# Shorter per-sample control tail: sigmoid exponential taken straight from PSUM, reordered threshold products, smaller peak subset

A Trainium2 kernel in raw Bass, reviewed for correctness before it was run.

## The reference

~~~python
import numpy as np
import jax
import jax.numpy as jnp
def _softmax(x, axis=-1):
    return jax.nn.softmax(x, axis=axis)
def _gelu(x):
    return jax.nn.gelu(x, approximate=True)
def _silu(x):
    return jax.nn.silu(x)
def _sigmoid(x):
    return jax.nn.sigmoid(x)
def _layernorm(x, axis=-1, eps=1e-5):
    m = jnp.mean(x, axis=axis, keepdims=True)
    v = jnp.var(x, axis=axis, keepdims=True)
    return (x - m) / jnp.sqrt(v + eps)
def _scatter_add(tgt, idx, src, axis=0):
    return tgt.at[idx].add(src)
def _segment_sum(src, seg, n):
    return jax.ops.segment_sum(src, seg, n)
kernel_name = 'mk_conv_preact_d1_conv_nchw512_abde29'
def setup_inputs(seed: int = 0):
    np.random.seed(seed)
    _w = jnp.asarray
    def _rec_inputs():
        import jax
        import jax.numpy as jnp
        _gk = jax.random.key(seed)
        x = -8.268e-05 + 0.9999 * jax.random.normal(jax.random.fold_in(_gk, 1), (32, 512, 56, 56), jnp.float32)
        return x
    x = _rec_inputs()
    def _L0_conv_setup():
        import jax, jax.numpy as jnp
        import numpy as np
        B, C, H, W = (32, 512, 56, 56)
        key = jax.random.key(seed)
        k1, k2, k3 = jax.random.split(key, 3)
        x = jax.random.normal(k1, (B, C, H, W), dtype=jnp.float32)
        scale = 1.0 / np.sqrt(C)
        W1 = jax.random.normal(k2, (C, C), dtype=jnp.float32) * scale
        W3 = jax.random.normal(k3, (C, C), dtype=jnp.float32) * scale
        return {'x': x, 'W1': W1, 'W3': W3}
    _L0_conv_all = _L0_conv_setup()
    _L0_conv_in = {k: v for k, v in _L0_conv_all.items() if k in ('W1', 'W3', )}
    del _L0_conv_all
    return {
        "x": x,
        "L0_conv_W1": _L0_conv_in["W1"],
        "L0_conv_W3": _L0_conv_in["W3"],
    }
def reference(x, L0_conv_W1, L0_conv_W3):
    import jax
    import jax.numpy as jnp
    def _L0_conv_ref(x, W1, W3):
        import jax, jax.numpy as jnp
        import numpy as np
        B, C, H, W = (32, 512, 56, 56)
        x = jax.nn.relu(x)
        avg_region = jnp.mean(x, axis=(2, 3), keepdims=True)
        peak_region = jnp.max(x, axis=(2, 3), keepdims=True)
        x = jnp.where(peak_region - avg_region < 0.5, 0.0, x)
        cmax = jnp.max(x, axis=1, keepdims=True)
        cmean = jnp.mean(x, axis=1, keepdims=True)
        bb = 1.0 - jnp.exp(-jnp.abs(cmax - cmean))
        x = bb * x
        x_max = jnp.max(x, axis=(2, 3), keepdims=True)
        pooled = jnp.mean(x, axis=(2, 3))
        control1 = jax.nn.sigmoid(pooled @ W1.T)[:, :, None, None]
        control3 = jax.nn.relu(pooled @ W3.T)
        control3 = jnp.where(control3 < 1.0, 1.2, control3)[:, :, None, None]
        thres = control1 * control3 * x_max
        return jnp.where(x < thres, 0.0, x)
    def _gn(v, G=32, eps=1e-5):
        B_, C_, H_, W_ = v.shape
        g = v.reshape(B_, G, C_ // G, H_, W_)
        m = jnp.mean(g, axis=(2, 3, 4), keepdims=True)
        s = jnp.var(g, axis=(2, 3, 4), keepdims=True)
        return ((g - m) / jnp.sqrt(s + eps)).reshape(v.shape)
    def _ln_c(v, eps=1e-6):
        m = jnp.mean(v, axis=1, keepdims=True)
        s = jnp.var(v, axis=1, keepdims=True)
        return (v - m) / jnp.sqrt(s + eps)
    def _ln_t(v, eps=1e-5):
        m = jnp.mean(v, axis=-1, keepdims=True)
        s = jnp.var(v, axis=-1, keepdims=True)
        return (v - m) / jnp.sqrt(s + eps)
    def _to_tokens(v):
        B_, C_, H_, W_ = v.shape
        return v.reshape(B_, C_, H_ * W_).transpose(0, 2, 1)
    def _from_tokens(t, like):
        B_, C_, H_, W_ = like.shape
        return t.transpose(0, 2, 1).reshape(B_, C_, H_, W_)
    x = x + _L0_conv_ref(_gn(x), L0_conv_W1, L0_conv_W3)
    return x
_drawn_inputs = setup_inputs
def setup_inputs(seed=0):
    import zlib
    import numpy as np
    out = dict(_drawn_inputs(seed))
    spreads = {}
    factors = {'L0_conv_W3': 7.162}
    for name, (base, spread) in spreads.items():
        noise = np.random.default_rng([zlib.crc32(name.encode()), seed]).standard_normal(out[name].shape)
        drawn = base * np.exp(spread * noise) if base else spread * noise
        out[name] = jnp.asarray(drawn.astype(out[name].dtype))
    for name, factor in factors.items():
        out[name] = (out[name] * factor).astype(out[name].dtype)
    return out
~~~

## The kernel before

This version passed the check below.

~~~python
from contextlib import ExitStack
import concourse.bass as bass
from concourse import mybir
F32 = mybir.dt.float32
BF16 = mybir.dt.bfloat16
I32 = mybir.dt.int32
ALU = mybir.AluOpType
ACT = mybir.ActivationFunctionType
AX = mybir.AxisListType
P = 128
GROUPS = 32
GN_EPS = 1e-5
PEAK_MARGIN = 0.5
CONTROL_FLOOR = 1.0
CONTROL_DEFAULT = 1.2
CHUNK = 392
BLOCK = 98
SUBSET = 128
BN_CHUNK = 448
SHARED = 1
RELOAD_LAG = 1
class Sample:
    def __init__(self, i, parity):
        self.i, self.parity = i, parity
    def count(self, per_sample, upto):
        return self.i * (2 * per_sample) + (self.parity * per_sample + upto)
    def slot_count(self, upto):
        return self.i * 16 + 16 * upto
    def next(self):
        return Sample(self.i, 1) if self.parity == 0 else Sample(self.i + 1, 0)
class Steps:
    def __init__(self, eng, sem, sample, per_sample):
        self.eng, self.sem, self.sample, self.per_sample = eng, sem, sample, per_sample
        self.done = 0
    def step(self, ins):
        self.done += 1
        ins.then_inc(self.sem, 1)
    def wait(self, back=0):
        self.eng.wait_ge(self.sem, self.sample.count(self.per_sample, self.done - back))
def gated_sparsifier(nc, x, w1, w3, out):
    B, C, H, W = x.shape
    HW = H * W
    T = C // P
    TA = T - SHARED
    Q = HW // CHUNK
    J = CHUNK // BLOCK
    NBLK = Q * J
    BANKS = Q // 4
    NG = 4
    GC = Q // NG
    GPIX = GC * CHUNK
    POOLED_GROUPS = [(g, g + 1) for g in range(NG)]
    NPOOL = len(POOLED_GROUPS)
    HALF = HW // 2
    NBN = HW // BN_CHUNK
    PER_GROUP = C // GROUPS
    assert T == 4 and Q == 8 and HW == Q * CHUNK and CHUNK == J * BLOCK and B % 2 == 0
    assert NBN * BN_CHUNK == HW
    x_tiles = x.rearrange("b (t p) h w -> b p t (h w)", p=P)
    out_tiles = out.rearrange("b (t p) h w -> b p t (h w)", p=P)
    with ExitStack() as ctx:
        def sb(name, shape, dt=F32):
            return ctx.enter_context(nc.sbuf_tensor(name, shape, dt))
        def ps(name, shape):
            return ctx.enter_context(nc.psum_tensor(name, shape, F32))
        def sem(name):
            return ctx.enter_context(nc.semaphore(name))
        xs = sb("xs", [P, 2, T, HW])
        rs = sb("rs", [P, SHARED + 2 * TA, HW])
        mx = sb("mx", [P, HW])
        wt = sb("wt", [P, 2, T, C])
        ident = sb("ident", [P, P])
        group_avg = sb("group_avg", [P, P])
        chan_avg = sb("chan_avg", [P, 32])
        ones = sb("ones", [P, 1])
        row_pick = sb("row_pick", [P, 4])
        part_pick = sb("part_pick", [P, 2])
        ident_bf = sb("ident_bf", [P, P], BF16)
        cmean_rows = sb("cmean_rows", [P, BANKS, CHUNK])
        control_sb = cmean_rows[:, :, :].rearrange("p b f -> p (b f)")[:, 0:C]
        half_neg = sb("half_neg", [P, T])
        bnst = sb("bnst", [P, 2, NBN, 6])
        bnag = sb("bnag", [P, 2, 2])
        bnsq = sb("bnsq", [P, 2])
        st = sb("st", [P, 2, T])
        gst = sb("gst", [P, 2, T])
        gsq = sb("gsq", [P, T])
        gvar = sb("gvar", [P, T])
        geps = sb("geps", [P, T])
        rstd = sb("rstd", [P, T])
        mrs = sb("mrs", [P, T])
        shift = sb("shift", [P, T])
        rsum = sb("rsum", [P, T])
        peak = sb("peak", [P, T])
        margin = sb("margin", [P, T])
        least = sb("least", [P, 1])
        fails = sb("fails", [P, 1])
        flag = sb("flag", [1, 1], I32)
        fpeak = sb("fpeak", [P, T])
        fmargin = sb("fmargin", [P, T])
        keep = sb("keep", [P, T])
        cmax = sb("cmax", [P, NBLK])
        diff = sb("diff", [P, NBLK])
        negdiff = sb("negdiff", [P, NBLK])
        expd = sb("expd", [P, NBLK])
        bb = sb("bb", [P, NBLK])
        bb_rest = sb("bb_rest", [P, NBLK])
        bb_parts = sb("bb_parts", [P, 3, NBLK], BF16)
        ymax_parts = sb("ymax_parts", [P, T, NG])
        ymax = sb("ymax", [P, T])
        pooled = sb("pooled", [P, T, NPOOL])
        logits = sb("logits", [P, 2 * T])
        exp_neg = sb("exp_neg", [P, T])
        den = sb("den", [P, T])
        control1 = sb("control1", [P, T])
        c3_high = sb("c3_high", [P, T])
        c3_low = sb("c3_low", [P, T])
        control3 = sb("control3", [P, T])
        control = sb("control", [P, T])
        thres = sb("thres", [P, T])
        ps_pix = ps("ps_pix", [P, 4, 512])
        ps_rows = ps("ps_rows", [P, BANKS, 512])
        ps_small = ps("ps_small", [P, 512])
        ps_group = ps("ps_group", [P, 512])
        ps_cols = ps_small[0:BLOCK, 0:NBLK]
        ps_control = ps_small[:, 64:64 + 2 * T].rearrange("p (m t) -> p m t", t=T)
        ps_count = ps_small[0:1, 128:129]
        def turn_banks(part):
            first = 2 * [0, 1, None, 0][part] if part != 2 else None
            return ps_rows[:, :, :] if part == 2 else ps_pix[:, first:first + 2, :]
        x_loaded = [[[sem(f"x_loaded_{p}_{t}_{h}") for h in range(2)] for t in range(T)] for p in range(2)]
        x_stored = [[[sem(f"x_stored_{p}_{t}_{h}") for h in range(2)] for t in range(T)] for p in range(2)]
        w_loaded = [sem("w1_loaded"), sem("w3_loaded")]
        settled = {e: sem(f"settled_{n}") for n, e in
                   (("pe", nc.tensor), ("dve", nc.vector), ("pool", nc.gpsimd), ("sp", nc.sync))}
        const_step = sem("const_step")
        const_step_pool = sem("const_step_pool")
        mrs_ready = sem("mrs_ready")
        consts_ready = sem("consts_ready")
        ones_ready = sem("ones_ready")
        w_turned = sem("w_turned")
        wt_ready = sem("wt_ready")
        act_step = sem("act_step")
        stats_act = sem("stats_act")
        stats_dve = sem("stats_dve")
        group_sums = sem("group_sums")
        group_copied = sem("group_copied")
        pool_step = sem("pool_step")
        affine_ready = sem("affine_ready")
        relu_done = sem("relu_done")
        fails_ready = sem("fails_ready")
        count_ready = sem("count_ready")
        flag_ready = sem("flag_ready")
        mask_step = sem("mask_step")
        r_final = sem("r_final")
        rows_tried = sem("rows_tried")
        rows_final = sem("rows_final")
        rows_copied = sem("rows_copied")
        cols_ready = sem("cols_ready")
        max_part = sem("max_part")
        turned = sem("turned")
        cmax_part = sem("cmax_part")
        negdiff_ready = sem("negdiff_ready")
        expd_ready = sem("expd_ready")
        bb_ready = sem("bb_ready")
        bb_rows = sem("bb_rows")
        gated = sem("gated")
        pooled_ready = sem("pooled_ready")
        control_rows = sem("control_rows")
        control_copied = sem("control_copied")
        control_ready = sem("control_ready")
        logits_ready = sem("logits_ready")
        exp_neg_ready = sem("exp_neg_ready")
        dve_step = sem("dve_step")
        kept = sem("kept")
        added = sem("added")
        def slot(parity, t):
            return t if t < SHARED else SHARED + TA * parity + (t - SHARED)
        def r_tile(s, t):
            return rs[:, slot(s.parity, t), :]
        ADD_CREDIT = 2 * 2 * T
        def wait_r_slot_free(eng, s, t):
            before = 1 if t < SHARED else 2
            eng.wait_ge(added, s.count(2 * T, ADD_CREDIT - 2 * T * before + 2 * (t + 1)))
        def wait_added(eng, s, t, h):
            eng.wait_ge(added, s.count(2 * T, ADD_CREDIT + 2 * t + h + 1))
        STATS_DVE = [1, 2]
        STATS_ACT = [0, 3]
        RELU_ORDER = [1, 2, 3, 0]
        def wait_loaded(eng, s, t, h):
            eng.wait_ge(x_loaded[s.parity][t][h], s.slot_count(1))
        def each_sample(eng, body):
            with eng.Fori(0, B // 2 - 1) as i:
                for parity in range(2):
                    body(Sample(i, parity), True, True)
            for parity in range(2):
                body(Sample(B // 2 - 1, parity), parity == 0, False)
        def settle(eng):
            eng.sem_inc(settled[eng], 1)
        block = ctx.enter_context(nc.Block())
        @block.sync
        def _(sp):
            def dram_half(tiles, s, t, h):
                return tiles[bass.ds(s.i * 2 + s.parity, 1), :, t, HALF * h:HALF * (h + 1)
                             ].rearrange("b p f -> (b p) f")
            def load(s, t, h):
                sp.dma_start(xs[:, s.parity, t, HALF * h:HALF * (h + 1)], dram_half(x_tiles, s, t, h)
                             ).then_inc(x_loaded[s.parity][t][h], 16)
            def store(s, t, h):
                wait_added(sp, s, t, h)
                settle(sp)
                sp.dma_start(dram_half(out_tiles, s, t, h), xs[:, s.parity, t, HALF * h:HALF * (h + 1)]
                             ).then_inc(x_stored[s.parity][t][h], 16)
            for t in range(T):
                for h in range(2):
                    load(Sample(0, 0), t, h)
            for m, w in enumerate((w1, w3)):
                sp.dma_start(rs[:, slot(1, SHARED + m), 0:T * C].rearrange("p (k c) -> p k c", k=T),
                             w.rearrange("(k p) c -> p k c", p=P)).then_inc(w_loaded[m], 16)
            for t in range(T):
                for h in range(2):
                    load(Sample(0, 1), t, h)
            def reload(s, t, h):
                sp.wait_ge(x_stored[s.parity][t][h], s.slot_count(1))
                settle(sp)
                load(Sample(s.i + 1, s.parity), t, h)
            def sample(s, _, has_second_next):
                halves = [(t, h) for t in range(T) for h in range(2)]
                for n, (t, h) in enumerate(halves):
                    store(s, t, h)
                    if has_second_next and n >= RELOAD_LAG:
                        reload(s, *halves[n - RELOAD_LAG])
                if has_second_next:
                    for t, h in halves[-RELOAD_LAG:]:
                        reload(s, t, h)
            each_sample(sp, sample)
            for parity in range(2):
                for t in range(T):
                    for h in range(2):
                        sp.wait_ge(x_stored[parity][t][h], 16 * (B // 2))
        @block.tensor
        def _(pe):
            def channel_mean_tile(s, t, last_sem):
                for q in range(Q):
                    b, k = q // 4, q % 4
                    mm = pe.matmul(ps_rows[32 * k:32 * k + 32, b, 0:CHUNK], chan_avg[:, :],
                                   r_tile(s, t)[:, CHUNK * q:CHUNK * (q + 1)],
                                   start=(t == RELU_ORDER[0]), stop=(t == RELU_ORDER[-1]), skip_group_check=True,
                                   tile_position=(0, 32 * k))
                if last_sem is not None:
                    mm.then_inc(last_sem, 1)
            order = RELU_ORDER
            def group_stats(s):
                pe.wait_ge(stats_act, s.count(1, 1))
                pe.wait_ge(stats_dve, s.count(1, 1))
                pe.matmul(ps_group[:, 0:2 * T], group_avg[:, :], st[:, :, :].rearrange("p a t -> p (a t)"),
                          start=True, stop=True).then_inc(group_sums, 1)
            def channel_mean_first(s):
                for n, t in enumerate(order[:-1]):
                    pe.wait_ge(relu_done, s.count(T, n + 1))
                    channel_mean_tile(s, t, None)
            pe.wait_ge(consts_ready, 1)
            pe.wait_ge(ones_ready, 1)
            for m in range(2):
                pe.wait_ge(w_loaded[m], 16)
                for k in range(T):
                    n = T * m + k
                    if n >= 4:
                        pe.wait_ge(wt_ready, n - 3)
                    for c in range(T):
                        mm = pe.transpose(ps_pix[:, n % 4, P * c:P * (c + 1)],
                                          rs[:, slot(1, SHARED + m), C * c + P * k:C * c + P * (k + 1)],
                                          ident[:, :])
                    mm.then_inc(w_turned, 1)
            group_stats(Sample(0, 0))
            channel_mean_first(Sample(0, 0))
            def sample(s, has_next, _):
                pe.wait_ge(fails_ready, s.count(1, 1))
                pe.matmul(ps_count, fails[:, :], ones[:, :], start=True, stop=True).then_inc(count_ready, 1)
                channel_mean_tile(s, order[-1], rows_tried)
                pe.wait_ge(flag_ready, s.count(1, 1))
                settle(pe)
                open_channels = pe.value_load(flag[0:1, 0:1], min_val=0, max_val=P)
                with pe.If(open_channels > 0):
                    pe.wait_ge(r_final, s.count(1, 1))
                    for n, t in enumerate(order):
                        channel_mean_tile(s, t, rows_final if n == T - 1 else None)
                with pe.Else():
                    pe.sem_inc(rows_final, 1)
                for part in range(4):
                    pe.wait_ge(max_part, s.count(4, part + 1))
                    if part == 2:
                        pe.wait_ge(rows_copied, s.count(1, 1))
                    if part == 3:
                        pe.wait_ge(cmax_part, s.count(4, 1))
                    for n in range(8):
                        blk = 8 * part + n
                        mm = pe.transpose(turn_banks(part)[0:BLOCK, n // 4, P * (n % 4):P * (n % 4 + 1)],
                                          mx[:, BLOCK * blk:BLOCK * (blk + 1)], ident[:, :])
                    mm.then_inc(turned, 1)
                for b in range(BANKS):
                    for j in range(J):
                        first = 4 * J * b + j
                        mm = pe.matmul(ps_cols[:, first:first + 3 * J + 1:J],
                                       cmean_rows[:, b, BLOCK * j:BLOCK * (j + 1)], row_pick[:, :],
                                       start=True, stop=True)
                mm.then_inc(cols_ready, 1)
                pe.wait_ge(bb_ready, s.count(1, 1))
                for g in range(NG):
                    if g >= 2:
                        pe.wait_ge(gated, s.count(NG * T, T * (g - 1)))
                    for n in range(GC * J):
                        blk = GC * J * g + n
                        for part in range(3):
                            mm = pe.matmul(ps_pix[:, 2 * (g % 2) + n // J, BLOCK * (n % J):BLOCK * (n % J + 1)],
                                           bb_parts[0:BLOCK, part, blk:blk + 1].to_broadcast([BLOCK, P]),
                                           ident_bf[0:BLOCK, 0:BLOCK], start=(part == 0), stop=(part == 2))
                    mm.then_inc(bb_rows, 1)
                for k in range(T):
                    pe.wait_ge(pooled_ready, s.count(T, k + 1))
                    for m in range(2):
                        first = 32 * (m + 2 * (k % 2))
                        mm = pe.matmul(ps_rows[first:first + NPOOL, 0, :], pooled[:, k, :], wt[:, m, k, :],
                                       start=(k < 2), stop=(k >= T - 2), skip_group_check=True,
                                       tile_position=(0, first))
                mm.then_inc(control_rows, 1)
                pe.wait_ge(control_copied, s.count(1, 1))
                for c in range(T):
                    mm = pe.matmul(ps_control[:, :, c], control_sb[:, P * c:P * (c + 1)], part_pick[:, :],
                                   start=True, stop=True)
                mm.then_inc(control_ready, 1)
                if has_next:
                    group_stats(s.next())
                    channel_mean_first(s.next())
            each_sample(pe, sample)
        @block.scalar
        def _(act):
            def stats_square(s, t):
                steps = Steps(act, act_step, s, 3)
                steps.done = 2 * STATS_ACT.index(t)
                spare = max(t, SHARED)
                for h in range(2):
                    wait_loaded(act, s, t, h)
                wait_r_slot_free(act, s, spare)
                steps.step(act.activation(r_tile(s, spare), xs[:, s.parity, t, :], ACT.Square,
                                          scale=float(HW) ** -0.5, accum_out=st[:, 1, t:t + 1]))
                return steps
            def stats_mean(s, t, steps):
                steps.wait()
                ins = act.activation(r_tile(s, max(t, SHARED)), xs[:, s.parity, t, :], ACT.Identity,
                                     scale=1.0 / HW, accum_out=st[:, 0, t:t + 1])
                if t == STATS_ACT[-1]:
                    ins.then_inc(stats_act, 1)
                else:
                    steps.step(ins)
            def stats(s, t):
                stats_mean(s, t, stats_square(s, t))
            def copy_group(s):
                act.wait_ge(group_sums, s.count(1, 1))
                act.activation(gst[:, :, :].rearrange("p a t -> p (a t)"), ps_group[:, 0:2 * T],
                               ACT.Identity).then_inc(group_copied, 1)
            def relu(s):
                act.wait_ge(affine_ready, s.count(1, 1))
                for t in RELU_ORDER:
                    if t != STATS_ACT[1]:
                        wait_r_slot_free(act, s, t)
                    act.activation(r_tile(s, t), xs[:, s.parity, t, :], ACT.Relu, bias=shift[:, t:t + 1],
                                   scale=rstd[:, t:t + 1], accum_out=rsum[:, t:t + 1]).then_inc(relu_done, 1)
            for t in STATS_ACT:
                stats(Sample(0, 0), t)
            copy_group(Sample(0, 0))
            relu(Sample(0, 0))
            act.wait_ge(wt_ready, 2 * T)
            def sample(s, has_next, _):
                act.wait_ge(rows_tried, s.count(1, 1))
                act.wait_ge(rows_final, s.count(1, 1))
                act.activation(cmean_rows[:, :, :], ps_rows[:, :, 0:CHUNK], ACT.Identity).then_inc(rows_copied, 1)
                if has_next:
                    steps = stats_square(s.next(), STATS_ACT[0])
                act.wait_ge(negdiff_ready, s.count(1, 1))
                act.activation(expd[0:BLOCK, :], negdiff[0:BLOCK, :], ACT.Exp).then_inc(expd_ready, 1)
                if has_next:
                    stats_mean(s.next(), STATS_ACT[0], steps)
                for part, (g0, g1) in enumerate(POOLED_GROUPS):
                    for t in range(T):
                        act.wait_ge(gated, s.count(NG * T, T * (g1 - 1) + t + 1))
                        y = r_tile(s, t)[:, GPIX * g0:GPIX * g1]
                        ins = act.activation(y, y, ACT.Identity, accum_out=pooled[:, t, part:part + 1])
                        if part == NPOOL - 1:
                            ins.then_inc(pooled_ready, 1)
                if has_next:
                    steps = stats_square(s.next(), STATS_ACT[1])
                act.wait_ge(control_rows, s.count(1, 1))
                act.activation(control_sb, ps_rows[:, 0, :], ACT.Identity).then_inc(control_copied, 1)
                act.wait_ge(logits_ready, s.count(1, 1))
                act.activation(exp_neg[:, :], logits[:, 0:T], ACT.Exp, scale=-1.0).then_inc(exp_neg_ready, 1)
                if has_next:
                    stats_mean(s.next(), STATS_ACT[1], steps)
                    copy_group(s.next())
                    relu(s.next())
            each_sample(act, sample)
        @block.vector
        def _(dve):
            MASK_STEPS = 7
            DVE_STEPS = 21
            dve.memset(chan_avg[:, :], 1.0 / C)
            dve.memset(ps_rows[:, 0, :], 0.0)
            dve.memset(half_neg[:, :], -0.5)
            dve.memset(ones[:, :], 1.0).then_inc(ones_ready, 1)
            def bn_chunks(s, t, chunks):
                for c in chunks:
                    ins = dve.bn_stats(bnst[:, t, c, :], xs[:, s.parity, STATS_DVE[t], BN_CHUNK * c:BN_CHUNK * (c + 1)])
                return ins
            def stats_part(s, n):
                per = 2 * NBN
                cut = [0, 1, 5, per]
                for u in range(cut[n], cut[n + 1]):
                    if u % NBN == 0:
                        wait_loaded(dve, s, STATS_DVE[u // NBN], 0)
                    if u % NBN == HALF // BN_CHUNK:
                        wait_loaded(dve, s, STATS_DVE[u // NBN], 1)
                    ins = bn_chunks(s, u // NBN, [u % NBN])
                return ins
            def stats_close(s, steps, ins):
                steps.step(ins)
                steps.wait()
                settle(dve)
                for t in range(2):
                    ins = dve.bn_aggr(bnag[:, t, :], bnst[:, t, :, :].rearrange("p c s -> p (c s)"))
                steps.step(ins)
                steps.wait()
                dve.tensor_copy(st[:, 0, 1:3], bnag[:, :, 0])
                steps.step(dve.tensor_tensor(bnsq[:, :], bnag[:, :, 0], bnag[:, :, 0], ALU.mult))
                steps.wait()
                dve.tensor_tensor(st[:, 1, 1:3], bnsq[:, :], bnag[:, :, 1], ALU.add).then_inc(stats_dve, 1)
            first = Sample(0, 0)
            steps = Steps(dve, const_step, first, 0)
            for n in range(3):
                ins = stats_part(first, n)
            stats_close(first, steps, ins)
            for n in range(2 * T):
                dve.wait_ge(w_turned, n + 1)
                dve.tensor_copy(wt[:, n // T, n % T, :], ps_pix[:, n % 4, :]).then_inc(wt_ready, 1)
            def mask_channels(s):
                masks = Steps(dve, mask_step, s, MASK_STEPS)
                dve.wait_ge(rows_tried, s.count(1, 1))
                for t in range(T):
                    ins = dve.tensor_reduce(fpeak[:, t:t + 1], r_tile(s, t), AX.X, ALU.max)
                masks.step(ins)
                masks.wait()
                masks.step(dve.scalar_tensor_tensor(fmargin[:, :], rsum[:, :], -1.0 / HW, fpeak[:, :],
                                                    ALU.mult, ALU.add))
                masks.wait()
                masks.step(dve.tensor_scalar(keep[:, :], fmargin[:, :], PEAK_MARGIN, None, ALU.is_ge))
                masks.wait()
                for t in range(T):
                    ins = dve.tensor_scalar(r_tile(s, t), r_tile(s, t), keep[:, t:t + 1], None, ALU.mult)
                masks.step(ins)
                masks.wait()
                return masks
            def sample(s, has_next, _):
                steps = Steps(dve, dve_step, s, DVE_STEPS)
                nxt = s.next() if has_next else None
                def max_step(n, h, after):
                    cols = slice(HALF * h, HALF * (h + 1))
                    prev = r_tile(s, RELU_ORDER[0]) if n == 0 else mx[:, :]
                    if n > 0:
                        after.wait(back=1)
                    return dve.tensor_tensor(mx[:, cols], prev[:, cols], r_tile(s, RELU_ORDER[n + 1])[:, cols], ALU.max)
                dve.wait_ge(relu_done, s.count(T, 2))
                steps.step(max_step(0, 0, steps))
                steps.step(max_step(0, 1, steps))
                dve.wait_ge(relu_done, s.count(T, T))
                a = slot(s.parity, SHARED)
                dve.tensor_reduce(peak[:, 0:SHARED], rs[:, 0:SHARED, 0:SUBSET], AX.X, ALU.max)
                steps.step(dve.tensor_reduce(peak[:, SHARED:T], rs[:, a:a + TA, 0:SUBSET], AX.X, ALU.max))
                steps.wait()
                steps.step(dve.scalar_tensor_tensor(margin[:, :], rsum[:, :], -1.0 / HW, peak[:, :],
                                                    ALU.mult, ALU.add))
                steps.wait()
                steps.step(dve.tensor_reduce(least[:, :], margin[:, :], AX.X, ALU.min))
                steps.wait()
                dve.tensor_scalar(fails[:, :], least[:, :], PEAK_MARGIN, None, ALU.is_lt
                                  ).then_inc(fails_ready, 1)
                steps.step(max_step(1, 0, steps))
                dve.wait_ge(count_ready, s.count(1, 1))
                dve.tensor_copy(flag[:, :], ps_count).then_inc(flag_ready, 1)
                steps.step(max_step(1, 1, steps))
                dve.wait_ge(flag_ready, s.count(1, 1))
                settle(dve)
                open_channels = dve.value_load(flag[0:1, 0:1], min_val=0, max_val=P)
                with dve.If(open_channels > 0):
                    masks = mask_channels(s)
                    for n in range(2):
                        for h in range(2):
                            ins = max_step(n, h, masks)
                            if (n, h) == (1, 1):
                                ins.then_inc(r_final, 1)
                            else:
                                masks.step(ins)
                    assert masks.done == MASK_STEPS
                with dve.Else():
                    dve.sem_inc(mask_step, MASK_STEPS)
                    dve.sem_inc(r_final, 1)
                steps.wait()
                dve.wait_ge(r_final, s.count(1, 1))
                for part in range(4):
                    cols = slice(GPIX * part, GPIX * (part + 1))
                    dve.tensor_tensor(mx[:, cols], mx[:, cols], r_tile(s, RELU_ORDER[T - 1])[:, cols], ALU.max
                                      ).then_inc(max_part, 1)
                for part in range(4):
                    dve.wait_ge(turned, s.count(4, part + 1))
                    ins = dve.tensor_reduce(
                        cmax[0:BLOCK, 8 * part:8 * (part + 1)],
                        turn_banks(part)[0:BLOCK, :, :].rearrange("p b (n c) -> p (b n) c", c=P), AX.X, ALU.max)
                    ins.then_inc(cmax_part, 1)
                dve.wait_ge(cmax_part, s.count(4, 4))
                dve.wait_ge(cols_ready, s.count(1, 1))
                steps.step(dve.tensor_tensor(diff[0:BLOCK, :], cmax[0:BLOCK, :], ps_cols, ALU.subtract))
                steps.wait()
                dve.scalar_tensor_tensor(negdiff[0:BLOCK, :], diff[0:BLOCK, :], -1.0, diff[0:BLOCK, :],
                                         ALU.mult, ALU.min).then_inc(negdiff_ready, 1)
                if has_next:
                    stats_part(nxt, 0)
                dve.wait_ge(expd_ready, s.count(1, 1))
                def cols_of(a):
                    return a[0:BLOCK, :]
                dve.tensor_scalar(cols_of(bb), cols_of(expd), -1.0, 1.0, ALU.mult, ALU.add)
                steps.step(dve.tensor_scalar(bb_parts[0:BLOCK, 0, :], cols_of(expd), -1.0, 1.0,
                                             ALU.mult, ALU.add))
                steps.wait()
                dve.tensor_tensor(cols_of(bb_rest), cols_of(bb), bb_parts[0:BLOCK, 0, :], ALU.subtract)
                steps.step(dve.tensor_tensor(bb_parts[0:BLOCK, 1, :], cols_of(bb), bb_parts[0:BLOCK, 0, :],
                                             ALU.subtract))
                steps.wait()
                dve.tensor_tensor(bb_parts[0:BLOCK, 2, :], cols_of(bb_rest), bb_parts[0:BLOCK, 1, :],
                                  ALU.subtract).then_inc(bb_ready, 1)
                if has_next:
                    stats_part(nxt, 1)
                for g in range(NG):
                    dve.wait_ge(bb_rows, s.count(NG, g + 1))
                    settle(dve)
                    b = 2 * (g % 2)
                    for t in range(T):
                        y = r_tile(s, t)[:, GPIX * g:GPIX * (g + 1)].rearrange("p (b f) -> p b f", f=CHUNK)
                        dve.tensor_tensor_reduce(out=y, in0=y, in1=ps_pix[:, b:b + 2, 0:CHUNK], scale=1.0,
                                                 scalar=0.0, op0=ALU.mult, op1=ALU.max,
                                                 accum_out=ymax_parts[:, t, g:g + 1]).then_inc(gated, 1)
                if has_next:
                    stats_close(nxt, steps, stats_part(nxt, 2))
                else:
                    dve.sem_inc(dve_step, 3)
                    steps.done += 3
                dve.wait_ge(gated, s.count(NG * T, NG * T))
                steps.step(dve.tensor_reduce(ymax[:, :], ymax_parts[:, :, :], AX.X, ALU.max))
                dve.wait_ge(control_ready, s.count(1, 1))
                dve.tensor_scalar(logits[:, 0:T], ps_control[:, 0, :], 1.0 / HW, None, ALU.mult
                                  ).then_inc(logits_ready, 1)
                steps.step(dve.tensor_scalar(logits[:, T:2 * T], ps_control[:, 1, :], 1.0 / HW, None, ALU.mult))
                steps.wait()
                dve.scalar_tensor_tensor(c3_high[:, :], logits[:, T:2 * T], CONTROL_FLOOR,
                                         logits[:, T:2 * T], ALU.is_ge, ALU.mult)
                steps.step(dve.tensor_scalar(c3_low[:, :], logits[:, T:2 * T], CONTROL_FLOOR, CONTROL_DEFAULT,
                                             ALU.is_lt, ALU.mult))
                steps.wait()
                steps.step(dve.tensor_tensor(control3[:, :], c3_high[:, :], c3_low[:, :], ALU.add))
                dve.wait_ge(exp_neg_ready, s.count(1, 1))
                steps.step(dve.tensor_scalar(den[:, :], exp_neg[:, :], 1.0, None, ALU.add))
                steps.wait()
                steps.step(dve.reciprocal(control1[:, :], den[:, :]))
                steps.wait()
                steps.step(dve.tensor_tensor(control[:, :], control1[:, :], control3[:, :], ALU.mult))
                steps.wait()
                steps.step(dve.tensor_tensor(thres[:, :], control[:, :], ymax[:, :], ALU.mult))
                steps.wait()
                def keep_tile(t):
                    r = r_tile(s, t)
                    return dve.scalar_tensor_tensor(r, r, thres[:, t:t + 1], r, ALU.is_ge, ALU.mult
                                                    ).then_inc(kept, 1)
                for t in range(T):
                    keep_tile(t)
                assert steps.done == DVE_STEPS, steps.done
            each_sample(dve, sample)
        @block.gpsimd
        def _(pool):
            POOL_STEPS = 4
            pool.memset(ident[:, :], 0.0)
            pool.memset(row_pick[:, :], 0.0)
            pool.memset(part_pick[:, :], 0.0)
            pool.memset(group_avg[:, :], 1.0 / PER_GROUP).then_inc(const_step_pool, 1)
            pool.wait_ge(const_step_pool, 1)
            pool.affine_select(out=ident[:, :], in_=ident[:, :], compare_op=ALU.not_equal, fill=1.0, base=0,
                               pattern=[[-1, P]], channel_multiplier=1)
            pool.affine_select(out=row_pick[:, :], in_=row_pick[:, :], compare_op=ALU.not_equal, fill=1.0,
                               base=0, pattern=[[-32, 4]], channel_multiplier=1)
            blocks = group_avg[:, :].rearrange("p (g c) -> p g c", c=PER_GROUP)
            pool.affine_select(out=blocks, in_=blocks, compare_op=ALU.is_ge, fill=0.0, base=0,
                               pattern=[[-PER_GROUP, P // PER_GROUP], [0, PER_GROUP]], channel_multiplier=1
                               ).then_inc(const_step_pool, 1)
            pool.wait_ge(const_step_pool, 2)
            for n in range(2 * NPOOL):
                pool.affine_select(out=part_pick[:, :], in_=part_pick[:, :], compare_op=ALU.not_equal, fill=1.0,
                                   base=-(n % NPOOL) - 64 * (n // NPOOL), pattern=[[-32, 2]],
                                   channel_multiplier=1).then_inc(const_step_pool, 1)
                pool.wait_ge(const_step_pool, 3 + n)
            pool.tensor_copy(ident_bf[:, :], ident[:, :])
            pool.affine_select(out=blocks, in_=blocks, compare_op=ALU.is_ge, fill=0.0, base=PER_GROUP - 1,
                               pattern=[[PER_GROUP, P // PER_GROUP], [0, PER_GROUP]], channel_multiplier=-1
                               ).then_inc(consts_ready, 1)
            pool.sem_inc(added, ADD_CREDIT)
            pool.wait_ge(ones_ready, 1)
            def affine(s):
                steps = Steps(pool, pool_step, s, POOL_STEPS)
                pool.wait_ge(group_copied, s.count(1, 1))
                steps.step(pool.tensor_tensor(gsq[:, :], gst[:, 0, :], gst[:, 0, :], ALU.mult))
                steps.wait()
                steps.step(pool.tensor_tensor(gvar[:, :], gst[:, 1, :], gsq[:, :], ALU.subtract))
                steps.wait()
                settle(pool)
                steps.step(pool.tensor_scalar(geps[:, :], gvar[:, :], 0.0, GN_EPS, ALU.max, ALU.add))
                steps.wait()
                pool.tensor_tensor(rstd[:, :], geps[:, :], half_neg[:, :], ALU.pow).then_inc(pool_step, 1)
                steps.done += 1
                steps.wait()
                pool.tensor_tensor(mrs[:, :], gst[:, 0, :], rstd[:, :], ALU.mult).then_inc(mrs_ready, 1)
                pool.wait_ge(mrs_ready, s.count(1, 1))
                settle(pool)
                pool.tensor_scalar(shift[:, :], mrs[:, :], -1.0, 1.0, ALU.mult, ALU.mult
                                   ).then_inc(affine_ready, 1)
                assert steps.done == POOL_STEPS
            affine(Sample(0, 0))
            def sample(s, has_next, _):
                if has_next:
                    affine(s.next())
                for t in range(T):
                    pool.wait_ge(kept, s.count(T, t + 1))
                    for h in range(2):
                        cols = slice(HALF * h, HALF * (h + 1))
                        xt = xs[:, s.parity, t, cols]
                        pool.tensor_tensor(xt, xt, r_tile(s, t)[:, cols], ALU.add).then_inc(added, 1)
            each_sample(pool, sample)
_INS = ["x", "L0_conv_W1", "L0_conv_W3"]
def kernel(**inputs):
    import numpy as np
    import concourse.bacc as bacc
    from concourse.bass_utils import run_bass_kernel_spmd
    nc = bacc.Bacc("TRN2", target_bir_lowering=False, num_devices=1, dynamic_dma_scratch_size=1024)
    arrays, args = {}, []
    for name in _INS:
        a = np.ascontiguousarray(inputs[name])
        arrays[f"in_{name}"] = a
        args.append(nc.dram_tensor(f"in_{name}", a.shape, mybir.dt.from_np(a.dtype), kind="ExternalInput").ap())
    shape = inputs["x"].shape
    args.append(nc.dram_tensor("out_0", shape, F32, kind="ExternalOutput").ap())
    gated_sparsifier(nc, *args)
    r = run_bass_kernel_spmd(nc, [arrays], core_ids=[0])
    return r.results[0]["out_0"]
~~~

## The change

The change shortens the dependent chain between the control matmuls and the final threshold. ScalarE now computes the sigmoid's exponential directly from the PSUM control sums, with the 1/HW factor folded into the activation scale, while VectorE evacuates only the second control. ScalarE copies the control rows before starting the next sample's square pass, so TensorE gets them sooner. VectorE multiplies control3 by the maximum while the exponential is in flight, and the early peak test scans 96 pixels instead of 128.

~~~diff
--- before.py
+++ after.py
@@ -14,9 +14,9 @@
 CONTROL_FLOOR = 1.0
 CONTROL_DEFAULT = 1.2
 CHUNK = 392
 BLOCK = 98
-SUBSET = 128
+SUBSET = 96
 BN_CHUNK = 448
 SHARED = 1
 RELOAD_LAG = 1
 class Sample:
@@ -108,9 +108,9 @@
         bb_parts = sb("bb_parts", [P, 3, NBLK], BF16)
         ymax_parts = sb("ymax_parts", [P, T, NG])
         ymax = sb("ymax", [P, T])
         pooled = sb("pooled", [P, T, NPOOL])
-        logits = sb("logits", [P, 2 * T])
+        logits = sb("logits", [P, T])
         exp_neg = sb("exp_neg", [P, T])
         den = sb("den", [P, T])
         control1 = sb("control1", [P, T])
         c3_high = sb("c3_high", [P, T])
@@ -387,14 +387,15 @@
                         y = r_tile(s, t)[:, GPIX * g0:GPIX * g1]
                         ins = act.activation(y, y, ACT.Identity, accum_out=pooled[:, t, part:part + 1])
                         if part == NPOOL - 1:
                             ins.then_inc(pooled_ready, 1)
-                if has_next:
-                    steps = stats_square(s.next(), STATS_ACT[1])
                 act.wait_ge(control_rows, s.count(1, 1))
                 act.activation(control_sb, ps_rows[:, 0, :], ACT.Identity).then_inc(control_copied, 1)
-                act.wait_ge(logits_ready, s.count(1, 1))
-                act.activation(exp_neg[:, :], logits[:, 0:T], ACT.Exp, scale=-1.0).then_inc(exp_neg_ready, 1)
+                if has_next:
+                    steps = stats_square(s.next(), STATS_ACT[1])
+                act.wait_ge(control_ready, s.count(1, 1))
+                act.activation(exp_neg[:, :], ps_control[:, 0, :], ACT.Exp, scale=-1.0 / HW
+                               ).then_inc(exp_neg_ready, 1)
                 if has_next:
                     stats_mean(s.next(), STATS_ACT[1], steps)
                     copy_group(s.next())
                     relu(s.next())
@@ -553,26 +554,24 @@
                     steps.done += 3
                 dve.wait_ge(gated, s.count(NG * T, NG * T))
                 steps.step(dve.tensor_reduce(ymax[:, :], ymax_parts[:, :, :], AX.X, ALU.max))
                 dve.wait_ge(control_ready, s.count(1, 1))
-                dve.tensor_scalar(logits[:, 0:T], ps_control[:, 0, :], 1.0 / HW, None, ALU.mult
-                                  ).then_inc(logits_ready, 1)
-                steps.step(dve.tensor_scalar(logits[:, T:2 * T], ps_control[:, 1, :], 1.0 / HW, None, ALU.mult))
-                steps.wait()
-                dve.scalar_tensor_tensor(c3_high[:, :], logits[:, T:2 * T], CONTROL_FLOOR,
-                                         logits[:, T:2 * T], ALU.is_ge, ALU.mult)
-                steps.step(dve.tensor_scalar(c3_low[:, :], logits[:, T:2 * T], CONTROL_FLOOR, CONTROL_DEFAULT,
+                steps.step(dve.tensor_scalar(logits[:, :], ps_control[:, 1, :], 1.0 / HW, None, ALU.mult))
+                steps.wait()
+                dve.scalar_tensor_tensor(c3_high[:, :], logits[:, :], CONTROL_FLOOR, logits[:, :],
+                                         ALU.is_ge, ALU.mult)
+                steps.step(dve.tensor_scalar(c3_low[:, :], logits[:, :], CONTROL_FLOOR, CONTROL_DEFAULT,
                                              ALU.is_lt, ALU.mult))
                 steps.wait()
                 steps.step(dve.tensor_tensor(control3[:, :], c3_high[:, :], c3_low[:, :], ALU.add))
+                steps.wait()
+                steps.step(dve.tensor_tensor(control[:, :], control3[:, :], ymax[:, :], ALU.mult))
                 dve.wait_ge(exp_neg_ready, s.count(1, 1))
                 steps.step(dve.tensor_scalar(den[:, :], exp_neg[:, :], 1.0, None, ALU.add))
                 steps.wait()
                 steps.step(dve.reciprocal(control1[:, :], den[:, :]))
                 steps.wait()
-                steps.step(dve.tensor_tensor(control[:, :], control1[:, :], control3[:, :], ALU.mult))
-                steps.wait()
-                steps.step(dve.tensor_tensor(thres[:, :], control[:, :], ymax[:, :], ALU.mult))
+                steps.step(dve.tensor_tensor(thres[:, :], control[:, :], control1[:, :], ALU.mult))
                 steps.wait()
                 def keep_tile(t):
                     r = r_tile(s, t)
                     return dve.scalar_tensor_tensor(r, r, thres[:, t:t + 1], r, ALU.is_ge, ALU.mult
~~~

## The check

The check is the build for the chip, then a run in the instruction-level simulator with its race detector on. The run must end, and the outputs must be finite and agree with the reference within bounds. The ways it can end:

A. it passes
B. a data race: two accesses to the same memory (SBUF, PSUM or DRAM) that nothing orders, a PSUM bank conflict among them
C. a semaphore race: a wait that different increments can meet, or an increment or clear that is not ordered with a wait and can change what the wait sees
D. deadlock or hang: instructions wait on each other for ever, whether the build finds the cycle, the simulator stops, or the run times out
E. NaN or inf turns up in an output or on the way
F. wrong values: finite, but they differ from the reference by more than the check allows
G. a read of memory that was never written or still holds another tile's data, or an access out of bounds
H. the build refuses the kernel: no space, an operand or instruction that the hardware rules do not allow, or a check of the builder such as low-precision accumulation
I. the chip stops the program with an error

## The review, before the run

**PSUM bank of `ps_small` (least trusted).** `ps_control` is columns 64..71 of `ps_small`, which is one 2 KiB bank.

- Before the change only VectorE read it. ScalarE got its half through SBUF after `logits_ready`.
- Now ScalarE runs `act.activation(exp_neg[:, :], ps_control[:, 0, :], ACT.Exp, ...)` and VectorE runs `dve.tensor_scalar(logits[:, :], ps_control[:, 1, :], ...)`.
- Both are released by the same `control_ready` count. VectorE waits on `exp_neg_ready` only later, before `den`, and ScalarE no longer waits on anything VectorE does after that read. Nothing orders the two reads.
- The bytes differ (columns 64..67 against 68..71), but the bank and all four quadrants are the same.
- The Trainium skill's PSUM page says that two engines in one bank and quadrant collide even when both only read, and at disjoint columns too.
- In most samples `stats_square` on ScalarE and `stats_close` on VectorE shift the two starts. In the last sample `has_next` is false, so neither runs, and both engines can be waiting on `control_ready` when TensorE posts it.
- The old kernel has no other such pair. `ps_group` has its own bank, TensorE writes `ps_rows` part 2 only after `rows_copied`, and the `bb` products alternate bank pairs.

The open question is whether the detector counts two reads of one bank as a conflict.

**Later writes to that bank.** The next TensorE write to `ps_small` is `ps_count` of the next sample, behind `fails_ready`. VectorE reaches that only after `dve.wait_ge(exp_neg_ready, ...)`, so the ScalarE read is ordered before it. Safe.

**`ps_rows` and `control_sb`.** The copy still waits for `control_rows`, which follows the `ps_cols` matmuls that read the aliased `cmean_rows`. TensorE waits for `control_copied` before reading `control_sb` and before `channel_mean_first(s.next())`. Safe.

**`exp_neg` reuse.** The next ScalarE write comes after `negdiff_ready` of the next sample, which VectorE posts after its `den` read and the waits behind it. Safe.

**Step counts.**
- VectorE has ten steps up to `bb_parts` part 1, then three in `stats_close` or the matching `sem_inc`.
- The tail is `ymax`, `logits`, `c3_low`, `control3`, `control`, `den`, `control1` and `thres`, which is eight.
- The total is 21, equal to `DVE_STEPS`.
- ScalarE still posts three `act_step` increments per next sample, in the same order.

**Same-engine dependencies.** `control` reads `control3` after a wait, and `ymax` is covered by the earlier cumulative wait. The wait after `den` covers `control` as well, and `thres` follows the wait on `control1`. Safe.

**Semaphores.** `control_ready` has one increment per sample from TensorE and now two waiters on monotone counts. `logits_ready` has no increment and no wait left, so it is merely unused.

**Deadlock.** The control copy needs only `control_rows`, whose inputs ScalarE has already posted. The moved `stats_square` waits for loads of the next sample and for `added` from the sample that used that parity slot before. Neither depends on the pending exponential. No cycle.

**Shapes and initialisation.** `logits` is `[P, T]` and every use takes all of it. TensorE writes all eight `ps_control` columns before `control_ready`.

**Numerics.**
- `exp(-sum/HW)` is the same function, and the reordered product changes only rounding.
- For 96 pixels, a channel misses a peak of about 0.9 with probability near 0.816^96, or 3e-9. Over 16,384 channels that is about 5e-5.
- A miss takes the exact masking path, so the result would still be right.

Everything except the shared bank closes on a line of code. That one place is unordered on every sample and has aligned starts on the last.

Chances: A 42%, B 51%, C 1%, D 1%, E 1%, F 2%, G 0.5%, H 1%, I 0.5%.

Forecast: B

## The result

The version failed with a data race.

~~~text
PsumBankConflict: PSUM bank conflict (core 0): DVE READ(ps_small) and the earlier Activation READ(ps_small) both use PSUM bank 6, partitions 0-31, and nothing orders them: the earlier instruction is Activation instruction #32 and engine DVE is only synchronized with Activation instructions through #30. Two engines may not access one 2048-byte PSUM bank within the same 32-partition quadrant at the same time, reads included and whether or not their bytes overlap (here partitions 0-127 on Activation and 0-127 on DVE): the bank is one single-ported RAM per partition and the hardware does not arbitrate. On trn2 the NEFF runs to completion and NRT reports TRAINIUM_NC_ERROR_TYPE_PSUM_COLLISION (NRT_EXEC_COMPLETED_WITH_ERR, code 1004), a colliding read can return corrupted data and a colliding Activation or DVE write is mostly dropped; measured for every pairing of a PE write, an Activation read or write and a DVE read or write in one block, clean across quadrants and across banks. Order the two with a semaphore wait, or put them on different banks. (neuron-cc's scheduler fences such pairs, in a pass concourse does not run; Tile serializes the accesses to each PSUM bank.)
Prior Instruction I-1640 : ACT Activation wait:S[control_ready]>=R[Activation_tmp_1544] out=[dt.float32@exp_neg_set:[[4, 128], [1, 4]]] in=[dt.float32@ps_small_set+64:[[512, 128], [1, 4]], 0, -0.00031887755102040814, 0] func=ActivationFunctionType.Exp  update:S[exp_neg_ready]++1
Current Instruction I-2135 : DVE TensorScalarPtr wait:S[control_ready]>=R[DVE_tmp_1970] out=[dt.float32@logits_set:[[4, 128], [1, 4]]] in=[dt.float32@ps_small_set+68:[[512, 128], [1, 4]], 0.00031887755102040814] op0=AluOpType.mult reverse0=False op1=AluOpType.bypass reverse1=False apply_transpose=False is_tensor_scalar_addr=False is_scalar_tensor_tensor=False is_tensor_tensor_scan=False negate_second_output=False  update:S[dve_step]++1
~~~

## The repair

A later version passed the same check. Against the failing version:

~~~diff
--- before.py
+++ after.py
@@ -109,7 +109,7 @@
         ymax_parts = sb("ymax_parts", [P, T, NG])
         ymax = sb("ymax", [P, T])
         pooled = sb("pooled", [P, T, NPOOL])
-        logits = sb("logits", [P, T])
+        logits = sb("logits", [P, 2 * T])
         exp_neg = sb("exp_neg", [P, T])
         den = sb("den", [P, T])
         control1 = sb("control1", [P, T])
@@ -392,9 +392,8 @@
                 act.activation(control_sb, ps_rows[:, 0, :], ACT.Identity).then_inc(control_copied, 1)
                 if has_next:
                     steps = stats_square(s.next(), STATS_ACT[1])
-                act.wait_ge(control_ready, s.count(1, 1))
-                act.activation(exp_neg[:, :], ps_control[:, 0, :], ACT.Exp, scale=-1.0 / HW
-                               ).then_inc(exp_neg_ready, 1)
+                act.wait_ge(logits_ready, s.count(1, 1))
+                act.activation(exp_neg[:, :], logits[:, 0:T], ACT.Exp, scale=-1.0).then_inc(exp_neg_ready, 1)
                 if has_next:
                     stats_mean(s.next(), STATS_ACT[1], steps)
                     copy_group(s.next())
@@ -422,23 +421,28 @@
                         wait_loaded(dve, s, STATS_DVE[u // NBN], 1)
                     ins = bn_chunks(s, u // NBN, [u % NBN])
                 return ins
-            def stats_close(s, steps, ins):
-                steps.step(ins)
-                steps.wait()
-                settle(dve)
+            def stats_aggregate():
                 for t in range(2):
                     ins = dve.bn_aggr(bnag[:, t, :], bnst[:, t, :, :].rearrange("p c s -> p (c s)"))
-                steps.step(ins)
-                steps.wait()
-                dve.tensor_copy(st[:, 0, 1:3], bnag[:, :, 0])
-                steps.step(dve.tensor_tensor(bnsq[:, :], bnag[:, :, 0], bnag[:, :, 0], ALU.mult))
-                steps.wait()
-                dve.tensor_tensor(st[:, 1, 1:3], bnsq[:, :], bnag[:, :, 1], ALU.add).then_inc(stats_dve, 1)
+                return ins
+            def stats_moments():
+                dve.tensor_copy(st[:, 0, STATS_DVE[0]:STATS_DVE[1] + 1], bnag[:, :, 0])
+                return dve.tensor_tensor(bnsq[:, :], bnag[:, :, 0], bnag[:, :, 0], ALU.mult)
+            def stats_mean_square():
+                dve.tensor_tensor(st[:, 1, STATS_DVE[0]:STATS_DVE[1] + 1], bnsq[:, :], bnag[:, :, 1], ALU.add
+                                  ).then_inc(stats_dve, 1)
             first = Sample(0, 0)
             steps = Steps(dve, const_step, first, 0)
             for n in range(3):
                 ins = stats_part(first, n)
-            stats_close(first, steps, ins)
+            steps.step(ins)
+            steps.wait()
+            settle(dve)
+            steps.step(stats_aggregate())
+            steps.wait()
+            steps.step(stats_moments())
+            steps.wait()
+            stats_mean_square()
             for n in range(2 * T):
                 dve.wait_ge(w_turned, n + 1)
                 dve.tensor_copy(wt[:, n // T, n % T, :], ps_pix[:, n % 4, :]).then_inc(wt_ready, 1)
@@ -547,23 +551,30 @@
                         dve.tensor_tensor_reduce(out=y, in0=y, in1=ps_pix[:, b:b + 2, 0:CHUNK], scale=1.0,
                                                  scalar=0.0, op0=ALU.mult, op1=ALU.max,
                                                  accum_out=ymax_parts[:, t, g:g + 1]).then_inc(gated, 1)
-                if has_next:
-                    stats_close(nxt, steps, stats_part(nxt, 2))
-                else:
-                    dve.sem_inc(dve_step, 3)
-                    steps.done += 3
+                def own_step(make):
+                    if has_next:
+                        steps.step(make())
+                    else:
+                        dve.sem_inc(dve_step, 1)
+                        steps.done += 1
                 dve.wait_ge(gated, s.count(NG * T, NG * T))
                 steps.step(dve.tensor_reduce(ymax[:, :], ymax_parts[:, :, :], AX.X, ALU.max))
+                own_step(lambda: stats_part(nxt, 2))
                 dve.wait_ge(control_ready, s.count(1, 1))
-                steps.step(dve.tensor_scalar(logits[:, :], ps_control[:, 1, :], 1.0 / HW, None, ALU.mult))
-                steps.wait()
-                dve.scalar_tensor_tensor(c3_high[:, :], logits[:, :], CONTROL_FLOOR, logits[:, :],
-                                         ALU.is_ge, ALU.mult)
-                steps.step(dve.tensor_scalar(c3_low[:, :], logits[:, :], CONTROL_FLOOR, CONTROL_DEFAULT,
+                steps.step(dve.tensor_scalar(logits[:, :], ps_small[:, 64:64 + 2 * T], 1.0 / HW, None, ALU.mult))
+                steps.wait()
+                dve.sem_inc(logits_ready, 1)
+                own_step(stats_aggregate)
+                dve.scalar_tensor_tensor(c3_high[:, :], logits[:, T:2 * T], CONTROL_FLOOR,
+                                         logits[:, T:2 * T], ALU.is_ge, ALU.mult)
+                steps.step(dve.tensor_scalar(c3_low[:, :], logits[:, T:2 * T], CONTROL_FLOOR, CONTROL_DEFAULT,
                                              ALU.is_lt, ALU.mult))
                 steps.wait()
+                own_step(stats_moments)
                 steps.step(dve.tensor_tensor(control3[:, :], c3_high[:, :], c3_low[:, :], ALU.add))
                 steps.wait()
+                if has_next:
+                    stats_mean_square()
                 steps.step(dve.tensor_tensor(control[:, :], control3[:, :], ymax[:, :], ALU.mult))
                 dve.wait_ge(exp_neg_ready, s.count(1, 1))
                 steps.step(dve.tensor_scalar(den[:, :], exp_neg[:, :], 1.0, None, ALU.add))
~~~

## Which parts matter

Each of these was run through the same check:

- only the part of the repair at lines 112 to 112 (from `logits = sb("logits", [P, T])`) of the failing version: was refused by the build ("AssertionError: tensor_scalar free size mismatch: AP[0] has 8 elements per partition, AP[1] has 4 elements per partition /   line 403, in gated_sparsifier: @block.vector /   line 582, in _: each_sample(dve, sample)")
- only the part of the repair at lines 395 to 397 (from `act.wait_ge(control_ready, s.count(1, 1))`) of the failing version: deadlocked ("DeadlockException: Deadlock detected! / simulate(): machine quiescent with 8 timeline(s) still parked — deadlock: /   core 0 I-1640: parked on SemWait { wait: SyncWait { sync_type: semaphore, id: 174, ant_name: Some("logits_ready"), wait_mode: sem_ge_reg, wait_value: None, wait_reg: Some("Activation_tmp_1544") }, receive_overhead_ns: 8 }")
- the repair without its part at lines 112 to 112 (from `logits = sb("logits", [P, T])`) of the failing version: was refused by the build ("AssertionError: tensor_scalar free size mismatch: AP[0] has 4 elements per partition, AP[1] has 8 elements per partition /   line 402, in gated_sparsifier: @block.vector /   line 593, in _: each_sample(dve, sample)")
- the repair without its part at lines 395 to 397 (from `act.wait_ge(control_ready, s.count(1, 1))`) of the failing version: failed with a data race ("PsumBankConflict: PSUM bank conflict (core 0): Activation READ(ps_small) and the earlier DVE READ(ps_small) both use PSUM bank 6, partitions 0-31, and nothing orders them: the earlier instruction is DVE instruction #104 and engine Activation is only synchronized with DVE instructions through #93. Two engines may not access one 2048-byte PSUM bank within the same 32-partition quadrant at the same time, reads included and whether or not their bytes overlap (here partitions 0-127 on DVE and 0-127 on Activation): the bank is one single-ported RAM per partiti")

## Why

The fault is the new pair of PSUM reads after the control matmuls. ScalarE runs `act.activation(exp_neg[:, :], ps_control[:, 0, :], ACT.Exp, scale=-1.0 / HW`. VectorE runs `steps.step(dve.tensor_scalar(logits[:, :], ps_control[:, 1, :], 1.0 / HW, None, ALU.mult))`.

`ps_control` is columns 64 to 71 of `ps_small`. `ps_pix` takes four banks, `ps_rows` two, and `ps_small` is the next, bank 6 in the message. The two reads start at columns 64 and 68 over all 128 partitions, so bank and quadrants coincide although the bytes do not.

Both instructions wait only on `control_ready`, as both printed lines show. ScalarE posts `exp_neg_ready` after its read, but VectorE waits for that only later, before `den`. After its read VectorE posts nothing that ScalarE waits for before the exponential.

The numbers fit the first sample. Counting only activation calls from 1, the prologue has four statistics passes, one group copy and four relus, nine in all. The first `sample` then has the row copy (10), a square pass (11), the first exponential (12), a mean pass (13), sixteen pooling passes (14 to 29), the control copy (30), the moved square pass (31) and the sigmoid exponential (32). VectorE knows ScalarE through #30 because TensorE waits for `control_copied` before it posts `control_ready`. Nothing carries #31 or #32 across.

Three parts of the repair work together:

- ScalarE again waits on `logits_ready` and reads `logits[:, 0:T]` from SBUF.
- VectorE evacuates all eight columns with `ps_small[:, 64:64 + 2 * T]`. It then waits for that step and runs `dve.sem_inc(logits_ready, 1)`.
- `logits` is `[P, 2 * T]` again, so the eight columns fit.

This cures the fault: ScalarE no longer touches `ps_small`, so no ScalarE and VectorE pair is left in that bank to order.

The runs of parts agree:

- Without the ScalarE part, the same conflict returns with DVE as the earlier reader.
- The ScalarE part alone deadlocks. In code order ScalarE's exponential waits on `logits_ready`; VectorE's wait on `exp_neg_ready` stands before `den` and depends on that exponential. The failing version has no increment of `logits_ready` left, so the first wait can never be met.
- Widening `logits` alone is refused with 8 against 4 elements, and leaving it narrow in the repair is refused with 4 against 8.

Splitting `stats_close` into `stats_aggregate`, `stats_moments` and `stats_mean_square`, with `own_step` and a plain `if has_next` spreading them through the tail, is rescheduling. It keeps three `dve_step` increments and does not touch `ps_small`. No run isolates it. `SUBSET = 96`, the earlier control copy and the reordered threshold product remain in the passing version, so they are not the cause.

A smaller repair, not run, would keep `stats_close` and change only the three parts above and the `logits[:, T:2 * T]` operands of `c3_high` and `c3_low`. Another, also not run, would move `dve.wait_ge(exp_neg_ready, s.count(1, 1))` ahead of the `logits` read, giving up the overlap. Whether other faults hid behind this first stop in the failing version is not shown directly, though the kept changes passed.

## On a chip

Yes, it can do harm: the Trainium skill's PSUM page reports that a ScalarE read and a VectorE read of one bank and quadrant raise a collision even at disjoint columns, with status 1004 and mostly wrong data for the colliding readers. The page measured streams of 16 accesses made to overlap. Whether these two four-column reads meet in time on a given sample is not shown, so the damage may be intermittent.

## The review in hindsight

The review was right. The deciding step was to look at the bank instead of the columns and then look for an edge: "Both are released by the same `control_ready` count. VectorE waits on `exp_neg_ready` only later, before `den`". It also recalled that two reads count as a collision, which was the one point it left open about the detector.

One step was not needed for this check. It argued that in most samples the statistics passes "shift the two starts" and that the last sample is the sharp case. The tool reports missing order, not closeness in time, and its instruction numbers fit the first sample, where `has_next` is true and the square pass stands before the exponential. The review did close with "unordered on every sample", so the letter was not affected.

## What to carry to other kernels

When a reader of PSUM moves to another engine, list every other access to that bank and quadrant, and demand a semaphore edge between the engines even for two reads of different columns. Two consumers released by the same producer's semaphore are ordered after the producer but not, by that alone, against each other. When an evacuation through SBUF is removed or restored, move its semaphore increment, its wait and the buffer's width together; the part runs here gave a deadlock, a size refusal or the same bank conflict when one was left out.
